# A change to a kernel

A Trainium2 kernel in raw Bass. Each change is traced through the code before it is run; then its result is given, and at the end why.

## The inputs

From the reference program:

~~~python
kernel_name = 'mk_xattn_seq_d4_seqx_r8_132c3b'
~~~

The reference program's inputs, by name, type and shape:

~~~text
x: float32 [16, 56, 256]
ctx_1024: float32 [16, 1500, 128]
pos_1xS: int32 [1, 56]
mask_BxS_ik0: int32 [16, 56]
mask_BxS2_bk0: bool [16, 1500]
L0_xattn_ln_in_w: float32 [256]
L0_xattn_ln_post_attn_w: float32 [256]
L0_xattn_ln_post_cross_w: float32 [256]
L0_xattn_v_qkv: float32 [256, 768]
L0_xattn_l_qkv: float32 [256, 768]
L0_xattn_v_dense: float32 [256, 256]
L0_xattn_l_dense: float32 [256, 256]
L0_xattn_cq_w: float32 [256, 128]
L0_xattn_ckv_w: float32 [128, 256]
L0_xattn_cdense_w: float32 [128, 256]
L0_xattn_v_gate: float32 [256, 688]
L0_xattn_v_up: float32 [256, 688]
L0_xattn_v_down: float32 [688, 256]
L0_xattn_l_gate: float32 [256, 688]
L0_xattn_l_up: float32 [256, 688]
L0_xattn_l_down: float32 [688, 256]
L1_xattn_W_mem: float32 [256, 128]
L1_xattn_W_gate: float32 [256, 512]
L1_xattn_b_gate: float32 [256]
L1_xattn_norm_w: float32 [256]
L2_xattn_ln_q_g: float32 [256]
L2_xattn_ln_q_b: float32 [256]
L2_xattn_Wq: float32 [256, 1024]
L2_xattn_Wkv: float32 [128, 2048]
L2_xattn_Wo: float32 [1024, 256]
L2_xattn_attn_gate: float32 [1]
L2_xattn_ln_ff_g: float32 [256]
L2_xattn_ln_ff_b: float32 [256]
L2_xattn_W1: float32 [256, 1024]
L2_xattn_W2: float32 [1024, 256]
L2_xattn_ff_gate: float32 [1]
L3_xattn_ln_q_g: float32 [256]
L3_xattn_ln_q_b: float32 [256]
L3_xattn_Wq: float32 [256, 1024]
L3_xattn_Wkv: float32 [128, 2048]
L3_xattn_Wo: float32 [1024, 256]
L3_xattn_attn_gate: float32 [1]
L3_xattn_ln_ff_g: float32 [256]
L3_xattn_ln_ff_b: float32 [256]
L3_xattn_W1: float32 [256, 1024]
L3_xattn_W2: float32 [1024, 256]
L3_xattn_ff_gate: float32 [1]
~~~

## The kernel

This version passes the check below. Parts that the changes do not touch are left out, as marked.

~~~python
from contextlib import ExitStack
import numpy as np
import concourse.bass as bass
from concourse import mybir
F32 = mybir.dt.float32
BF16 = mybir.dt.bfloat16
F16 = mybir.dt.float16
I32 = mybir.dt.int32
U8 = mybir.dt.uint8
ALU = mybir.AluOpType
ACT = mybir.ActivationFunctionType
AX_X = mybir.AxisListType.X
P = 128
B, S, D = 16, 56, 256
T = B * S
HT = T // 2
HB = B // 2
KD = D // P
NK, C = 1500, 128
CHUNKS, KT = 4, 3
CK = NK // CHUNKS
TK = CK // KT
HEADS = 16
PAIRS = HEADS // 2
PR = 2 * S
HD0, CHD0, HDX = 16, 8, 64
MLP = 688
MT = (MLP + P - 1) // P
MR = MLP - (MT - 1) * P
# ... lines 30 to 34 left out
GR = P // QG
GC = HEADS // QG * S
# ... lines 37 to 40 left out
UP = 16.0
SHIFT = UP * UP
STACKED = 16 * 3 * QG
QP = 64
VECTORS = ["L0_xattn_ln_in_w", "L0_xattn_ln_post_cross_w", "L0_xattn_ln_post_attn_w", "L1_xattn_b_gate",
           "L1_xattn_norm_w"] + [f"L{n}_xattn_{v}" for n in (2, 3) for v in ("ln_q_g", "ln_q_b", "ln_ff_g", "ln_ff_b")]
T_N, T_S, T_SPREV, T_SPAR, T_E, T_WORD, T_LIST = 0, B, 2 * B, 3 * B, 4 * B, 4 * B + 3, 5 * B + 3
T_END = T_LIST + CHUNKS * B
W_S, W_SPAR, W_FIRST = 3, 10, 17
def constants():
    ident = np.eye(P, dtype=np.float32)
    mean = np.full((P, P), 1.0 / D, np.float32)
# ... lines 53 to 96 left out
class Evacuations:
# ... lines 98 to 100 left out
        self.before = None
    def add(self, tag, engine):
        first = self.before is not None and self.n == self.before[0]
        if first:
            self.order = []
        k = len(self.order)
        old = self.order[k - self.BANKS] if k >= self.BANKS else None
        self.at[tag] = (self.n, k % self.BANKS, engine, self.count[engine] + 1, old, self.before is not None)
        self.order.append(tag)
        self.n += 1
        self.count[engine] += 1
    def loop(self):
        self.before = (self.n, dict(self.count))
    def per_iteration(self, what):
        return self.n - self.before[0] if what == "n" else self.count[what] - self.before[1][what]
def schedule():
# ... lines 117 to 123 stand in the diff
    for h in range(2):
# ... lines 125 to 137 stand in the diff
            ev.add(("down", h, m), "dve")
    for h in range(2):
        ev.add(("q1", h), "act")
    for h in range(2):
        for m in range(KD):
            ev.add(("mc", h, m), "act")
    for h in range(2):
        for m in range(KD):
            ev.add(("mgate", h, m), "act")
    ev.loop()
    for m in range(XT + 1):
        for h in range(2):
            if m < XT:
                ev.add(("q", h, m), "dve")
        if m >= 1:
            for h in range(2):
                for j in range(2):
                    ev.add(("qk", h, 2 * (m - 1) + j), "act")
# ... lines 156 to 165 left out
def half(h):
    return slice(h * HT, (h + 1) * HT)
def build(nc, a, out):
    ctx = ExitStack()
    with ctx:
# ... lines 171 to 173 left out
        def sem(name):
            if name not in sems:
                sems[name] = ctx.enter_context(nc.semaphore(name))
            return sems[name]
        ev = schedule()
# ... lines 179 to 181 left out
        bank = [psum[:, i, :] for i in range(8)]
        const = sb("const", [P, nconst])
        K = {n: const[:, s:e] for n, (s, e) in where.items()}
        ident, mean = K["ident"], K["mean"]
# ... lines 186 to 188 left out
        X = sb("X", [P, KD, T])
        XN = sb("XN", [P, KD, T])
        XA = sb("XA", [P, KD, T])
        XB = sb("XB", [P, KD, T])
        std = sb("std", [P, T])
        vm = sb("vm", [P, T])
# ... lines 195 to 197 left out
        R = sb("R", [P, B * HEADS * S])
# ... lines 199 to 210 left out
        O = [sb(f"O{p}", [P, PAIRS, C]) for p in range(2)]
# ... lines 212 to 214 left out
        ON = [WB[:, (4 + p) * PAIRS * C:(5 + p) * PAIRS * C].rearrange("p (r c) -> p r c", r=PAIRS)
              for p in range(2)]
        rl = [sb(f"rl{p}", [P, PAIRS]) for p in range(2)]
        qkv = R[:, 0:5376].rearrange("p (m t) -> p m t", m=3 * KD)
# ... lines 219 to 221 left out
        s_v = [R[:, o + 2304:o + 2816].rearrange("p (b m d k) -> p b m d k", b=2, m=2, d=2) for o in s_at]
        s_p = [t.rearrange("p (h k) -> p h k", h=HEADS) for t in
               (R[:, 8192:9216], O[0][:, :, :].rearrange("p r c -> p (r c)"))]
        s_pT = [t.rearrange("p (r q) -> p r q", r=PAIRS) for t in
# ... lines 226 to 231 stand in the diff
        m_ctxN = [[t.rearrange("p (t c) -> p t c", c=C) for t in ts] for ts in
                  ([ctxN_all[:, :], m_at[0][:, NK:]], [t[:, NK:] for t in m_at[1:]])]
        z_p = [t[:, 0:HEADS * S] for t in pe_q] + [t[:, :, :].rearrange("p r c -> p (r c)")[:, 0:HEADS * S] for t in O]
        z_v = [t.rearrange("p (t c) -> p t c", t=NT) for t in
               (ctxN_all[:, :], XB[:, :, :].rearrange("p k t -> p (k t)")[:, 0:NT * C])]
        z_sum = [XN[:, k, :] for k in range(2)]
        z_qh = pe_q[0][:, 0:T // 2].bitcast(F16)
        z_ql = pe_q[0][:, T // 2:T].bitcast(F16)
        z_dh, z_dl = (t[:, :, :].rearrange("p k t -> p (k t)").bitcast(F16)
                      .rearrange("p (b h s) -> p b h s", b=B, h=4) for t in (XB, XN))
# ... lines 242 to 274 left out
        rows = R[:, :].rearrange("p (b h s) -> p b h s", b=B, h=HEADS)
        hv = R[:, 0:MT * T].rearrange("p (m t) -> p m t", m=MT)
        hl = R[:, MT * T:2 * MT * T].rearrange("p (m t) -> p m t", m=MT)
        hid = R[:, 0:(FF // P) * T].rearrange("p (m t) -> p m t", m=FF // P)
        def vector(name, k, l=None):
            return vec[:, VECTORS.index(name), k:k + 1]
# ... lines 281 to 290 left out
        def emptied(eng, tag, l=0):
            n, bk, engine, count, old, looped = ev.at[tag]
            if looped:
                count = l * ev.per_iteration(engine) + count
            if looped:
                wait_alone(eng, "emptied_" + engine, count)
            else:
                eng.wait_ge(sem("emptied_" + engine), count)
        def all_emptied(eng, l):
            for engine in ("act", "dve"):
                eng.wait_ge(sem("emptied_" + engine), l * ev.per_iteration(engine) + ev.before[1][engine])
        def take(eng, tag, l=0):
            eng.wait_ge(sem("acc_ready"), product_number(tag, l) + 1)
            return bank[ev.at[tag][1]]
# ... lines 305 to 357 left out
        def _(sp):
            def load(dst, src, name):
                sp.dma_start(dst, src).then_inc(sem(name), 16)
# ... lines 361 to 423 left out
            def attention_weights(l):
                load(x_wq, a["x_wq"][bass.ds(l, 1)].rearrange("o (k p) m -> p (o k) m", p=P), "xatt_in")
                src = a["x_wkT"][bass.ds(l, 1)].rearrange("o (m j d) c -> j d (o m) c", j=2, d=HDX)
                dst = x_wkT.rearrange("p (m j) c -> p m j c", j=2)
# ... lines 428 to 467 left out
            sp.dma_start(out.rearrange("(k p) t -> p k t", p=P), X[:, :, :]).then_inc(sem("out_done"), 16)
            sp.wait_ge(sem("out_done"), 16)
        @block.gpsimd
        def _(pool):
# ... lines 472 to 487 left out
            def stage_tokens(i, p):
                pool.wait_ge(sem("sa_vT"), i + 1)
                for bb in range(2):
                    t0 = i * PR + bb * S
                    for m in range(2):
                        last = nc.gpsimd.tensor_tensor(
# ... lines 494 to 496 left out
                last.then_inc(sem("sa_staged"), 1)
# ... lines 498 to 500 left out
            def attention(x, l, total):
                c = CFG[x]
                n, M, rounds, N = c["pairs"], c["rows"], c["rounds"], c["walks"]
                def clear(b, p):
                    nc.gpsimd.memset(nmax[p][:, 0:n], BIG)
                    nc.gpsimd.memset(lsum[p][:, 0:n], 0.0)
                    nc.gpsimd.memset(O[p][:, 0:n, :], 0.0).then_inc(sem(x + "_clear"), 1)
                def stage(b, p):
# ... lines 509 to 511 left out
                    if n == 1:
                        dst, src = m_q[p][:, :, 0:S], XA[:, 0, bass.ds(b * PR, PR)].rearrange("p (j s) -> p j s", j=2)
                    else:
                        dst, src = pe_q[p][:, 0:n * M], R[:, bass.ds(b * HEADS * S, HEADS * S)]
                    nc.gpsimd.tensor_copy(dst, src).then_inc(sem(x + "_staged"), 1)
                def finish(b, p):
                    pool.wait_ge(sem(x + "_inverse"), l * N + b + 1)
                    wait_alone(pool, x + "_oT", rounds * (l * N + b + 1))
                    nc.gpsimd.tensor_tensor(
                        ON[p][0:M, 0:n, :], O[p][0:M, 0:n, :],
                        rl[p][0:M, 0:n].rearrange("p (h o) -> p h o", o=1).to_broadcast([M, n, C]),
                        ALU.mult).then_inc(sem(x + "_normed"), 1)
# ... lines 524 to 557 left out
            with pool.Fori(0, 2) as l:
                emptied(pool, ("qk", 1, HEADS - 1), l)
                attention("x2", l, total)
        @block.scalar
        def _(act):
# ... lines 563 to 566 left out
            act.sem_inc(sem("sa_out"), 1)
            act.sem_inc(sem("m_rows"), 1)
            act.wait_ge(sem("const_in"), 48)
            nc.scalar.activation(gates[:, :], gates[:, :], ACT.Tanh).then_inc(sem("gates_ready"), 1)
            act.wait_ge(sem("small_clear"), 1)
# ... lines 572 to 578 stand in the diff
                    nc.scalar.activation(std[:, half(h)], bank[6 + h][:, 0:HT], ACT.Sqrt,
                                         bias=eps[:, :]).then_inc(sem(tag + "_std"), 1)
            def copy(tag, dst, l=0, func=ACT.Copy, rows=P, **kw):
                src = take(act, tag, l)
                nc.scalar.activation(dst, src[0:rows, 0:HT], func, **kw).then_inc(sem("emptied_act"), 1)
            def copy_rows(tag, h, head, l=0):
                src = take(act, tag, l)
                nc.scalar.activation(rows[:, HB * h:HB * (h + 1), head, :],
                                     src[:, 0:HT].rearrange("p (b s) -> p b s", b=HB), ACT.Copy)\
# ... lines 588 to 596 stand in the diff
                tokens = lambda m: qkv[:, m:m + 2, bass.ds(i * PR, PR)].rearrange("p m (b s) -> p m b s", b=2)
                nc.scalar.activation(s_q[p][:, :, :, 0:S].rearrange("p b m s -> p m b s"), tokens(0), ACT.Copy)
                for d in range(2):
                    last = nc.scalar.activation(s_v[p][:, :, :, d, 0:S].rearrange("p b m s -> p m b s"), tokens(4),
                                                ACT.Copy)
                last.then_inc(sem("sa_staged_qv"), 1)
            def sa_exps(i, p):
                act.wait_ge(sem("sa_shifted"), i + 1)
                nc.scalar.activation(s_p[p], s_p[p], ACT.Exp, scale=float(HD0) ** -0.5).then_inc(sem("sa_exp"), 1)
            def sa_turned(i, p):
                act.wait_ge(sem("sa_turned"), i + 1 + 2)
                act.wait_ge(sem("sa_ctx"), i + 1)
                for j in range(2):
                    last = nc.scalar.activation(s_pT[p][:, 4 * j:4 * j + 4, :],
                                                bank[3 + j][:, :].rearrange("p (r q) -> p r q", r=4), ACT.Copy)
                last.then_inc(sem("sa_pT"), 1)
            def sa_attended(i):
                act.wait_ge(sem("sa_ctx"), i + 1 + 2)
                dst = XN[:, :, bass.ds(i * PR, PR)].rearrange("p m (b q) -> p m b q", b=2)
                nc.scalar.activation(dst, bank[5][:, 0:4 * S].rearrange("p (b m q) -> p m b q", b=2, m=2), ACT.Copy)\
                    .then_inc(sem("sa_out"), 1)
            def sa_turn(i, p, first=False, last=False, behind=True):
                if behind:
                    sa_stage(i + 2, p)
                if not last:
# ... lines 622 to 626 left out
            emptied(act, ("turn", 1, 3))
            emptied(act, ("qkv", 1, 5))
# ... lines 629 to 633 left out
                sa_turn(2 * i + 1, 1)
                sa_turn(2 * i + 2, 0)
            sa_turn(HB - 3, 1)
            sa_turn(HB - 2, 0, behind=False)
            sa_turn(HB - 1, 1, last=True, behind=False)
# ... lines 639 to 646 stand in the diff
                for k in range(2):
                    act.wait_ge(sem("z_unit"), ALL_UNITS * b + UNITS + k + 1 + 1)
                    nc.scalar.activation(
                        QS[3 * GR:P, :, bass.ds(b, 1), PR * k:PR * (k + 1)].rearrange("p g b n -> p (g b) n"),
                        bank[4 + k][3 * GR:P, 0:2 * GC].rearrange("p (g n) -> p g n", g=QG),
                        ACT.Copy).then_inc(sem("z_shifts"), 1)
            def high_keys(b, c):
# ... lines 654 to 656 left out
                nc.scalar.activation(z_kh[:, c * PC:(c + 1) * PC], bank[7][:, 0:PC], ACT.Copy, scale=UP)\
# ... lines 658 to 669 left out
            def exps(b, t):
# ... lines 671 to 678 left out
                nc.scalar.activation(z_p[t % 4][0:TK, :].rearrange("p (k n) -> p k n", k=2), psum[0:TK, s:s + 2, 0:2 * GC],
                                     ACT.Exp, scale=float(CHD0) ** -0.5 / (UP * UP)).then_inc(sem("z_probs"), 1)
# ... lines 681 to 701 left out
            def attention(x, l, total):
# ... lines 703 to 742 left out
                def finish(b, p):
                    for r in range(rounds):
                        act.wait_ge(sem(x + "_oT"), (l * N + b) * rounds + r + 1 + 2 * rounds)
                        w = per * M
                        dst, src = R[:, bass.ds(b * HEADS * S + r * w, w)], bank[2 + r][:, 0:w]
                        if n == 1:
                            dst = XB[:, 0, bass.ds(b * PR, PR)].rearrange("p (j s) -> p j s", j=2)
                            src = src.rearrange("p (j q) -> p j q", j=2)[:, :, 0:S]
                        nc.scalar.activation(dst, src, ACT.Copy).then_inc(sem(x + "_rows"), 1)
# ... lines 752 to 761 left out
                        rows_of_context(0, 0, f)
                over_walks(act, N, begin, attend)
                finish(N - 1, 1)
            squares("n3", lambda e, h: emptied(e, ("cdense", h, 1)), X)
# ... lines 766 to 775 stand in the diff
            for h in range(2):
                for m in range(KD):
                    copy(("mc", h, m), XA[:, m, half(h)])
            for h in range(2):
                for m in range(KD):
                    copy(("mgate", h, m), XN[:, m, half(h)], func=ACT.Sigmoid, bias=vector("L1_xattn_b_gate", m))
            squares("n4", lambda e, h: e.wait_ge(sem("fused"), h + 1), XN)
# ... lines 783 to 785 left out
            with act.Fori(0, 2) as l:
                squares("nq", lambda e, h: e.wait_ge(sem("nq_centred"), 2 * l + h + 1), XN)
# ... lines 788 to 797 left out
                squares("nf", lambda e, h: e.wait_ge(sem("nf_centred"), 2 * l + h + 1), XN)
                roots("nf", eps5, l)
                for h in range(2):
                    for m in range(FF // P):
                        copy(("ff1", h, m), hid[:, m, half(h)], l, func=ACT.Gelu)
        @block.vector
        def _(dve):
# ... lines 805 to 808 left out
            def then(ins):
                step[1] += 1
                ins.then_inc(sem("dve_step"), 1)
                dve.wait_ge(sem("dve_step"), step[0] + step[1])
            def inc_empty(ins):
                ins.then_inc(sem("emptied_dve"), 1)
            dve.wait_ge(sem("small_clear"), 1)
            dve.wait_ge(sem("masks_in"), 48)
            dve.wait_ge(sem("const_in"), 48)
            is1 = R[:, 0:T]
            then(V.tensor_scalar(is1, ints, 1.0, None, ALU.is_equal))
# ... lines 820 to 825 stand in the diff
                    then(V.reciprocal(std[:, half(h)], std[:, half(h)]))
                    for k in range(KD):
                        last = V.scalar_tensor_tensor(dst[:, k, half(h)], src[:, k, half(h)], vector(w, k),
                                                      std[:, half(h)], ALU.mult, ALU.mult)
                    last.then_inc(sem(tag + "_ready"), 1)
            def by_expert(tag, h):
                for k in range(KD):
                    last = V.tensor_tensor(XA[:, k, half(h)], XN[:, k, half(h)], vm[:, half(h)], ALU.mult)
                then(last)
                for k in range(KD):
                    last = V.tensor_tensor(XB[:, k, half(h)], XN[:, k, half(h)], XA[:, k, half(h)], ALU.subtract)
                last.then_inc(sem(tag), 1)
            def add_to_x(tag, m, h, l=0, gate=None):
                src = take(dve, tag, l)
                if gate is None:
                    inc_empty(V.tensor_tensor(X[:, m, half(h)], X[:, m, half(h)], src[:, 0:HT], ALU.add))
# ... lines 842 to 851 stand in the diff
            dve.wait_ge(sem("onehot_clear"), 1)
            V.tensor_scalar(onehot[0:S, :], posf[0:S, :], K["row"][0:S, :], None, ALU.is_equal)\
                .then_inc(sem("onehot"), 1)
            then(V.tensor_copy(maskf[0:B, :], masku[0:B, :]))
            any4, any1, none, go, place, many = (small[0:B, 0:4], small[0:B, 4:5], small[0:B, 5:6], small[0:B, 6:10],
                                                 small[0:B, 10:14], small[0:B, 14:15])
            then(V.tensor_reduce(any4, maskf[0:B, :].rearrange("p (c k) -> p c k", c=CHUNKS), AX_X, ALU.max))
            then(V.tensor_reduce(any1, any4, AX_X, ALU.max))
            then(V.tensor_scalar(none, any1, -1.0, 1.0, ALU.mult, ALU.add))
            then(V.tensor_scalar(go, any4, none, None, ALU.max))
            then(V.tensor_reduce(many, go, AX_X, ALU.add))
            for c in range(1, CHUNKS):
                then(V.tensor_tensor(place[:, c:c + 1], place[:, c - 1:c], go[:, c - 1:c], ALU.add))
            for j in range(CHUNKS):
                is_j, numbered = small[0:B, 20:24], small[0:B, 24:28]
                then(V.tensor_scalar(is_j, place, float(j), None, ALU.is_equal))
                then(V.tensor_tensor(is_j, is_j, go, ALU.mult))
                for c in range(CHUNKS):
                    last = V.tensor_scalar(numbered[:, c:c + 1], is_j[:, c:c + 1], float(c), None, ALU.mult)
                then(last)
                then(V.tensor_reduce(small[0:B, 16 + j:17 + j], numbered, AX_X, ALU.add))
            then(V.tensor_scalar(maskf[0:B, :], maskf[0:B, :], -1.0, BIG, ALU.add, ALU.mult))
            V.tensor_scalar(biasb[0:B, :], maskf[0:B, :], any1, None, ALU.mult)
            then(V.tensor_scalar(small[:, 30:31], small[:, 4:5], D * float(HDX) ** -0.5, None, ALU.mult))
            V.tensor_scalar(R[:, 13880:13880 + B], ident[:, 0:B], small[:, 30:31], None, ALU.mult)
# ... lines 877 to 885 stand in the diff
                    V.tensor_copy(sinT[:, :], bank[4][:, S:2 * S])
                    V.tensor_copy(anys[:, :], bank[4][:, PR:PR + B])
                    V.tensor_copy(table[0:1, :], bank[5][0:1, 0:T_END]).then_inc(sem("table_ready"), 1)
                    dve.wait_ge(sem("table_ready"), 1)
            bs = lambda t: t[:, :].rearrange("p (o s) -> p o s", o=1).to_broadcast([P, HB, S])
            by_seq = lambda ap: ap.rearrange("p (b s) -> p b s", b=HB)
            for h in range(2):
                for m in range(2 * KD):
                    src = take(dve, ("turn", h, m))
                    V.tensor_tensor(by_seq(XN[:, m % 2, half(h)]), by_seq(src[:, 0:HT]), bs(sinT), ALU.mult)
                    then(V.tensor_tensor(by_seq(qkv[:, m, half(h)]), by_seq(qkv[:, m, half(h)]), bs(cosT), ALU.mult))
                    inc_empty(V.tensor_tensor(qkv[:, m, half(h)], qkv[:, m, half(h)], XN[:, m % 2, half(h)], ALU.add))
# ... lines 898 to 902 left out
            def sa_shift(i, p, count):
                dve.wait_ge(sem("sa_scores"), i + 1)
                dve.wait_ge(sem("sa_turned"), i + 1)
                for m in range(2):
                    last = V.tensor_tensor(s_p[p][:, 8 * m:8 * m + 8, :],
# ... lines 908 to 910 left out
                last.then_inc(sem("sa_masked"), 1)
# ... lines 912 to 914 left out
                V.tensor_tensor(s_p[p], s_p[p], wide(s_mx), ALU.subtract).then_inc(sem("sa_shifted"), 1)
                dve.wait_ge(sem("sa_vT"), i + 1 + 2)
                dve.wait_ge(sem("sa_ctx"), i + 1)
                for j in range(2):
                    src = bank[2][QP * j:QP * j + QP, :].rearrange("p (b r i d) -> p b r i d", b=2, r=PAIRS, i=2)
                    last = V.tensor_copy(s_vbd[p][QP * j:QP * j + QP, :, :, HD0 * j:HD0 * j + HD0], src[:, :, :, j, :])
                last.then_inc(sem("sa_vbd"), 1)
            def sa_divide(i, p, count):
                dve.wait_ge(sem("sa_exp"), i + 1)
                V.tensor_reduce(s_sum, s_p[p], AX_X, ALU.add).then_inc(sem("dve_step"), 1)
                dve.wait_ge(sem("dve_step"), count + 1)
                V.reciprocal(s_inv, s_sum).then_inc(sem("dve_step"), 1)
                dve.wait_ge(sem("dve_step"), count + 2)
                V.tensor_tensor(s_p[p], s_p[p], wide(s_inv), ALU.mult).then_inc(sem("sa_probs"), 1)
# ... lines 929 to 937 left out
            step[0] += HB * SA
            for h in range(2):
                dve.wait_ge(sem("sa_out"), HB // 2 * (h + 1) + 1)
                by_expert("experts2", h)
# ... lines 942 to 948 stand in the diff
            def low_keys(b, c):
                dve.wait_ge(sem("z_kh"), PIECES * b + c + 1)
                V.scalar_tensor_tensor(z_kl[:, c * PC:(c + 1) * PC], bank[7][:, 0:PC], UP, z_kh[:, c * PC:(c + 1) * PC],
                                       ALU.mult, ALU.subtract).then_inc(sem("z_kl"), 1)
# ... lines 953 to 957 left out
            def combine(b):
# ... lines 959 to 961 left out
                V.tensor_scalar(z_max[0:PR, :], z_max[0:PR, :], 1.0 / SHIFT, None, ALU.mult).then_inc(sem("z_max"), 1)
            def diagonal(b):
                dve.wait_ge(sem("z_max"), b + 1)
                dve.wait_ge(sem("z_unit"), ALL_UNITS * b + 1)
                V.tensor_tensor(z_turn[0:PR, :].rearrange("p (r n) -> p r n", r=PAIRS),
                                ident[0:PR, 0:PR].rearrange("p (o n) -> p o n", o=1).to_broadcast([PR, PAIRS, PR]),
                                z_max[0:PR, :].rearrange("p (r o) -> p r o", o=1).to_broadcast([PR, PAIRS, PR]),
                                ALU.mult).then_inc(sem("z_diagonal"), 1)
            def divide(b):
                dve.wait_ge(sem("z_pv"), NT * b + NT + 4)
                for x in range(2):
                    last = V.tensor_tensor(z_own[:, x], bank[6][:, x * GC:(x + 1) * GC].rearrange("p (h s) -> p s h", h=4),
                                           K["quad"].rearrange("p (o h) -> p o h", o=1).to_broadcast([P, S, 4]), ALU.mult)
                last.then_inc(sem("z_divide"), 1)
                dve.wait_ge(sem("z_divide"), 3 * b + 1)
                V.tensor_reduce(z_few, z_own.rearrange("p x s h -> p (x s) h"), AX_X, ALU.add)                    .then_inc(sem("z_divide"), 1)
                dve.wait_ge(sem("z_divide"), 3 * b + 2)
                V.reciprocal(z_few[:, S:2 * S], z_few[:, S:2 * S]).then_inc(sem("z_divide"), 1)
                dve.wait_ge(sem("z_divide"), 3 * b + 3)
                V.tensor_tensor(XA[:, 1, bass.ds(b * S, S)], z_few[:, 0:S], z_few[:, S:2 * S], ALU.mult)                    .then_inc(sem("z_done"), 1)
# ... lines 982 to 997 left out
            for dst, src in ((z_dh, z_qh), (z_dl, z_ql)):
                for h in range(4):
                    last = V.tensor_scalar(dst[:, :, h, :], src.rearrange("p (b s) -> p b s", b=B),
                                           K["quad"][:, h:h + 1], None, ALU.mult)
            last.then_inc(sem("z_split"), 1)
# ... lines 1003 to 1010 left out
            def attention(x, l, total):
# ... lines 1012 to 1014 left out
                def maximum(p, e0, u):
# ... lines 1016 to 1022 left out
                    V.scalar_tensor_tensor(ddec[0:M, q:q + 1], cmax[0:M, q:q + 1], old, old,
                                           ALU.min, ALU.subtract).then_inc(sem(x + "_newmax"), 1)
# ... lines 1025 to 1027 left out
                def add(p, e0, u):
                    g, q, j = e0 * n + u, u % 4, u % n
                    dve.wait_ge(sem(x + "_expd"), g + 1 + 2)
                    dve.wait_ge(sem(x + "_pv"), g + 1 + 2)
                    if n == 1:
                        dve.wait_ge(sem(x + "_added"), g + 4)
                    else:
                        V.tensor_copy(nmax[p][0:M, j:j + 1], nnew[0:M, q:q + 1])
                    V.scalar_tensor_tensor(O[p][0:M, j, :], O[p][0:M, j, :], alpha[0:M, q:q + 1],
                                           bank[6 + u % 2][0:M, 0:C], ALU.mult, ALU.add)
                    V.scalar_tensor_tensor(lsum[p][0:M, j:j + 1], lsum[p][0:M, j:j + 1], alpha[0:M, q:q + 1],
                                           rsum[0:M, q:q + 1], ALU.mult, ALU.add).then_inc(sem(x + "_added"), 1)
# ... lines 1040 to 1042 left out
                def main(b, p, e0, i, word):
                    for u in range(U - 1):
                        if u + 2 < U:
                            maximum(p, e0, u + 2)
                        if u >= 1:
                            add(p, e0, u - 1)
                def tail(b, p, e0, i):
                    add(p, e0, U - 2)
                    add(p, e0, U - 1)
# ... lines 1052 to 1055 left out
                def attend(b, p, before, behind):
                    end = walk(dve, x, b, p, l, total, first, main, tail,
                         lambda: begin(b + 1, 1 - p) if behind else None)
                    dve.wait_ge(sem(x + "_added"), end * n + 4)
                    V.reciprocal(rl[p][0:M, 0:n], lsum[p][0:M, 0:n]).then_inc(sem(x + "_inverse"), 1)
                over_walks(dve, N, begin, attend)
# ... lines 1062 to 1080 stand in the diff
            attention("x1", 0, None)
            for h in range(2):
                for m in range(KD):
                    emptied(dve, ("mgate", h, m))
                    then(V.tensor_tensor(XN[:, m, half(h)], XN[:, m, half(h)], XA[:, m, half(h)], ALU.mult))
                    last = V.tensor_tensor(XN[:, m, half(h)], XN[:, m, half(h)], X[:, m, half(h)], ALU.add)
                last.then_inc(sem("fused"), 1)
            dve.wait_ge(sem("fused"), 2)
            normalise("n4", XN, X, "L1_xattn_norm_w")
# ... lines 1090 to 1095 left out
            with dve.Fori(0, 2) as l:
                step[0], step[1] = start + l * BX, 0
                def layer_norm(tag, g, b):
                    for h in range(2):
                        dve.wait_ge(sem(tag + "_mean"), 2 * l + h + 1)
                        for k in range(KD):
                            last = V.tensor_tensor(XN[:, k, half(h)], X[:, k, half(h)], bank[6 + h][:, 0:HT],
                                                   ALU.subtract)
                        last.then_inc(sem(tag + "_centred"), 1)
                    for h in range(2):
                        dve.wait_ge(sem(tag + "_std"), 2 * l + h + 1)
                        then(V.reciprocal(std[:, half(h)], std[:, half(h)]))
                        for k in range(KD):
                            last = V.tensor_tensor(XN[:, k, half(h)], XN[:, k, half(h)], std[:, half(h)], ALU.mult)
                        then(last)
                        for k in range(KD):
                            last = V.tensor_scalar(XN[:, k, half(h)], XN[:, k, half(h)], xvec(g, k, l), xvec(b, k, l),
                                                   ALU.mult, ALU.add)
                        last.then_inc(sem(tag + "_ready"), 1)
# ... lines 1115 to 1121 left out
                for h in range(2):
                    for m in range(KD):
                        dve.wait_ge(sem("wo_ready"), 4 * l + 2 * h + m + 1)
                        last = V.scalar_tensor_tensor(X[:, m, half(h)], bank[4 + 2 * h + m][:, 0:HT],
                                                      gates[:, bass.ds(2 * l, 1)], X[:, m, half(h)], ALU.mult, ALU.add)
                        last.then_inc(sem("attended"), 1)
# ... lines 1128 to 1132 left out
                emptied(dve, ("ff2", 1, 1), l)
# ... lines 1134 to 1136 left out
        def _(pe):
# ... lines 1138 to 1144 left out
            def product(tag, parts, l=0):
                n, bk, engine, count, old, looped = ev.at[tag]
                if old is not None:
                    emptied(pe, old, l)
                for i, (w, m) in enumerate(parts):
                    mm = pe.matmul(bank[bk][0:w.shape[-1], 0:HT], w, m, start=(i == 0), stop=(i == len(parts) - 1))
# ... lines 1151 to 1165 stand in the diff
            for h in range(2):
                pe.wait_ge(sem("experts1"), h + 1)
                for m in range(3 * KD):
                    product(("qkv", h, m), [(features(w_qkv[:, x, k], m), src[:, k, half(h)])
                                            for x, src in enumerate((XA, XB)) for k in range(KD)])
                if h == 0:
# ... lines 1172 to 1175 left out
                    pe.matmul(bank[4][:, PR:PR + B], mean, R[:, 13880:13880 + B], start=True, stop=True)
                    pe.matmul(bank[5][0:1, 0:T_LIST], small[:, 14:15], K["route"], start=True, stop=False)
                    pe.matmul(bank[5][0:1, T_WORD:T_WORD + B], small[:, 16:17], K["first"], start=False, stop=True)
                    for j in range(CHUNKS):
                        mm = pe.matmul(bank[5][0:1, T_LIST + j * B:T_LIST + (j + 1) * B], small[:, 16 + j:17 + j],
                                       ident[:, 0:B], start=True, stop=True)
                    mm.then_inc(sem("setup_products"), 1)
# ... lines 1183 to 1187 left out
            def sa_scores(i, p):
# ... lines 1189 to 1191 left out
                for m in range(2):
                    for bb in range(2):
                        mm = pe.matmul(bank[m][QP * bb:QP * bb + QP, :], s_q[p][:, bb, m, :],
                                       s_k[p][:, bb, m].rearrange("p h k -> p (h k)"), start=True, stop=True)
                mm.then_inc(sem("sa_scores"), 1)
                pe.wait_ge(sem("sa_vbd"), i + 1)
                for bb in range(2):
                    for m in range(2):
                        o = (2 * bb + m) * P
                        mm = pe.transpose(bank[2][:, o:o + P], s_v[p][:, bb, m].rearrange("p d k -> p (d k)"), ident)
                mm.then_inc(sem("sa_vT"), 1)
            def sa_turned(i, p):
                pe.wait_ge(sem("sa_probs"), i + 1)
                pe.wait_ge(sem("sa_pT"), i + 1)
                for r in range(PAIRS):
                    mm = pe.transpose(bank[3 + r // 4][:, (r % 4) * P:(r % 4 + 1) * P],
                                      s_p[p][:, 2 * r:2 * r + 2, :].rearrange("p h k -> p (h k)"), ident)
                mm.then_inc(sem("sa_turned"), 1)
            def sa_attended(i, p):
# ... lines 1211 to 1213 left out
                for bb in range(2):
                    for r in range(PAIRS):
                        q, o = 32 * (r % 4), (2 * bb + r // 4) * S
                        mm = pe.matmul(bank[5][q:q + 32, o:o + S], s_vbd[p][:, bb, r, :],
                                       s_pT[p][:, r, QP * bb:QP * bb + S], start=True, stop=True)
                mm.then_inc(sem("sa_ctx"), 1)
# ... lines 1220 to 1256 left out
            def values(b, p, c):
# ... lines 1258 to 1261 left out
                for j in range(4):
                    t = 4 * c + j
                    mm = pe.matmul(bank[7][0:TK, j * C:(j + 1) * C], z_ctx[p][:, t * TK:(t + 1) * TK], w_cv,
                                   start=True, stop=True)
                mm.then_inc(sem("z_v"), 1)
# ... lines 1267 to 1284 left out
            def scores(b, p, t):
# ... lines 1286 to 1288 left out
                for g in range(QG):
                    mm = pe.matmul(bank[2 * (t % 2) + g // 2][0:TK, g % 2 * GC:(g % 2 + 1) * GC],
                                   KS[:, p, g, t * TK:(t + 1) * TK],
                                   QS[:, g, bass.ds(b, 1), :].rearrange("p b n -> p (b n)"), start=True, stop=True)
                mm.then_inc(sem("z_scores"), 1)
            def attended(b, p, t):
# ... lines 1295 to 1299 left out
                for g in range(QG):
                    q, cols = slice(g * GR, (g + 1) * GR), slice(g * GC, (g + 1) * GC)
                    mm = pe.matmul(bank[6][q, 0:GC], z_v[p][0:TK, t, q], z_p[t % 4][0:TK, cols],
                                   start=(t == 0), stop=(t == NT - 1))
                if t == NT - 1:
                    pe.wait_ge(sem("z_sums"), SUMS * b + SUMS + SUMS)
                    parts = [z_p[(t - 1) % 4], z_p[t % 4], z_sum[p]]
                    for i, part in enumerate(parts):
                        for g in range(QG):
                            mm = pe.matmul(bank[6][g * GR:(g + 1) * GR, GC:2 * GC], z_ones[0:TK, :],
                                           part[0:TK, g * GC:(g + 1) * GC], start=(i == 0), stop=(i == 2))
                mm.then_inc(sem("z_pv"), 1)
# ... lines 1312 to 1346 left out
            def attention(x, l, total, even, odd):
# ... lines 1348 to 1350 left out
                def scores(b, p, e0, i, u, cid, landed):
# ... lines 1352 to 1355 left out
                    if not c["masked"]:
                        for j in range(2):
                            mm = pe.matmul(bank[u % 2][QP * j:QP * (j + 1), 0:CK], m_q[p][:, j, :],
                                           m_ctxT[p][j][:, u * CK:(u + 1) * CK], start=True, stop=True)
                    else:
                        pe.matmul(bank[u % 2][0:M, 0:CK], pe_q[p][:, j * M:(j + 1) * M], ctxT[p],
                                  start=True, stop=False)
                        mm = pe.matmul(bank[u % 2][0:M, 0:CK],
                                       selb[:, :, :].rearrange("p b m -> p (b m)")[:, bass.ds(b * PR, M)],
                                       biasb[:, bass.ds(cid * CK, CK)], start=False, stop=True)
                    mm.then_inc(sem(x + "_scores"), 1)
                def turn(e0, u):
# ... lines 1368 to 1370 left out
                    for t in range(KT):
                        mm = pe.transpose(bank[4 + u % 2][0:TK, t * M:(t + 1) * M],
                                          probs[u % 2][0:M, t:CK:KT], ident[0:M, 0:M])
                    mm.then_inc(sem(x + "_turned"), 1)
                def attended(p, e0, u):
# ... lines 1376 to 1380 left out
                    for t in range(KT):
                        if not c["masked"]:
                            for j in range(2):
                                q = slice(QP * j, QP * (j + 1))
                                mm = pe.matmul(bank[6 + u % 2][q, 0:C], pT[u % 2][0:TK, t, q],
                                               m_ctxN[p][j][0:TK, u * KT + t, :], start=(t == 0), stop=(t == KT - 1))
                        else:
                            mm = pe.matmul(bank[6 + u % 2][0:M, 0:C], pT[u % 2][0:TK, t, 0:M],
                                           ctxN[p][0:TK, t, :], start=(t == 0), stop=(t == KT - 1))
                    mm.then_inc(sem(x + "_pv"), 1)
# ... lines 1391 to 1399 left out
                def rows_of_context(b, p, f):
# ... lines 1401 to 1404 left out
                    for k in range(4):
                        u, t = (t0 + k) // KT, (t0 + k) % KT
                        mm = pe.transpose(bank[3][0:TK, k * C:(k + 1) * C],
                                          m_ctxT[p][j][:, u * CK + t:(u + 1) * CK:KT], ident)
                    mm.then_inc(sem("m_turned"), 1)
# ... lines 1410 to 1426 left out
                def finish(b, p):
                    wait_alone(pe, x + "_normed", l * N + b + 1)
                    for r in range(rounds):
# ... lines 1430 to 1433 left out
                        mm.then_inc(sem(x + "_oT"), 1)
# ... lines 1435 to 1487 left out
            with pe.Fori(0, 2) as l:
# ... lines 1489 to 1505 left out
                for m in range(XT + 1):
                    if m < XT:
                        for h in range(2):
# ... lines 1509 to 1514 left out
                            mm.then_inc(sem("acc_ready"), 1)
                    if m >= 1:
                        k = m - 1
                        for h in range(2):
                            emptied(pe, ("av", h, k), l)
                            for mo in range(KD):
                                mm = pe.matmul(bank[4 + 2 * h + mo][:, 0:HT], features(x_wo[:, k], mo),
                                               XA[:, k % 2, half(h)], start=(k == 0), stop=(k == XT - 1))
                                if k == XT - 1:
                                    mm.then_inc(sem("wo_ready"), 1)
# ... lines 1525 to 1575 left out
~~~

## The check

Each version is built for the chip and then run in the instruction-level simulator with its race detector on. The run must end, and the outputs must be finite and agree with the reference within bounds. A version can fail by a data race, a semaphore race, a deadlock, NaN or inf, wrong values, a read of memory that it has not written, or a refusal by the build. The simulator fills memory that was never written with NaN and refuses most reads of bytes that still belong to an earlier tile.

## Change 1, to the kernel above

~~~diff
--- before.py
+++ after.py
@@ -117,7 +117,7 @@
     ev = Evacuations()
     for h in range(2):
         for m in range(3 * KD):
-            ev.add(("qkv", h, m), "act" if m % 2 else "dve")
+            ev.add(("qkv", h, m), "dve")
     for h in range(2):
         for m in range(2 * KD):
             ev.add(("turn", h, m), "dve")
@@ -125,13 +125,13 @@
         for m in range(KD):
             ev.add(("dense0", h, m), "dve")
     for h in range(2):
-        ev.add(("cq", h), "act")
+        ev.add(("cq", h), "dve")
     for h in range(2):
         for m in range(KD):
             ev.add(("cdense", h, m), "dve")
     for h in range(2):
         for m in range(MT):
-            ev.add(("gate", h, m), "act")
+            ev.add(("gate", h, m), "dve")
             ev.add(("up", h, m), "dve")
     for h in range(2):
         for m in range(KD):
@@ -226,6 +226,8 @@
                 (R[:, 9216:10240], O[1][:, :, :].rearrange("p r c -> p (r c)"))]
         s_vbd = [t.rearrange("p (b r n) -> p b r n", b=2, r=PAIRS) for t in (R[:, 10240:10752], pe_q[0][:, 0:512])]
         s_mx, s_sum, s_inv = small[:, 0:16], lsum_all[:, 0:16], nmax_all[:, 0:16]
+        sq0 = [t[:, :, :].rearrange("p r c -> p (r c)")[:, 0:T].rearrange("p (k t) -> p k t", k=KD) for t in O]
+        std_v, std_l = (t[:, :, :].rearrange("p r c -> p (r c)")[:, 0:T] for t in O)
         m_q = [t[:, 0:P].rearrange("p (j q) -> p j q", j=2) for t in pe_q]
         m_at = [R[:, o:o + NK + CHUNKS * KT * C] for o in (2 * MT * T, 0, NK + CHUNKS * KT * C)]
         m_ctxT = [[ctxT_all[:, :], m_at[0][:, 0:NK]], [t[:, 0:NK] for t in m_at[1:]]]
@@ -572,7 +574,8 @@
             def squares(tag, ready, src, l=0):
                 for h in range(2):
                     ready(act, h)
-                    nc.scalar.activation(XB[:, :, half(h)], src[:, :, half(h)], ACT.Square).then_inc(sem(tag + "_sq"), 1)
+                    dst = sq0[h] if tag in ("n1", "n2", "n3") else XB[:, :, half(h)]
+                    nc.scalar.activation(dst, src[:, :, half(h)], ACT.Square).then_inc(sem(tag + "_sq"), 1)
             def roots(tag, eps, l=0):
                 for h in range(2):
                     act.wait_ge(sem(tag + "_var"), 2 * l + h + 1)
@@ -588,9 +591,6 @@
                     .then_inc(sem("emptied_act"), 1)
             squares("n1", lambda e, h: e.wait_ge(sem("x_in"), 16), X)
             roots("n1", eps6)
-            for h in range(2):
-                for m in range(1, 3 * KD, 2):
-                    copy(("qkv", h, m), qkv[:, m, half(h)])
             act.sem_inc(sem("sa_pT"), 1)
             def sa_stage(i, p):
                 wait_alone(act, "sa_vT", i + 1)
@@ -639,8 +639,6 @@
             sa_attended(HB - 1)
             squares("n2", lambda e, h: emptied(e, ("dense0", h, 1)), X)
             roots("n2", eps6)
-            for h in range(2):
-                copy(("cq", h), XA[:, 0, half(h)], scale=UP)
             act.sem_inc(sem("z_probs"), 2)
             act.sem_inc(sem("z_shifts"), 2)
             def shifts(b):
@@ -766,10 +764,9 @@
             roots("n3", eps6)
             for h in range(2):
                 for m in range(MT):
-                    if m >= 2:
-                        emptied(act, ("up", h, m - 2))
-                    r = P if m < MT - 1 else MR
-                    copy(("gate", h, m), XN[0:r, m % 2, half(h)], func=ACT.Silu, rows=r)
+                    emptied(act, ("gate", h, m))
+                    g = XN[0:P if m < MT - 1 else MR, m % 2, half(h)]
+                    nc.scalar.activation(g, g, ACT.Silu).then_inc(sem("silu"), 1)
             for h in range(2):
                 copy(("q1", h), XA[:, 0, half(h)], scale=float(D) ** -0.5)
             attention("x1", 0, None)
@@ -820,6 +817,15 @@
             is1v, vmv = is1.rearrange("p (b s) -> p b s", b=B), vm[:, :].rearrange("p (b s) -> p b s", b=B)
             V.tensor_tensor(vmv[:, :, 0:S - 1], is1v[:, :, 0:S - 1], is1v[:, :, 1:S], ALU.mult)
             then(V.memset(vmv[:, :, S - 1:S], 0.0))
+            def weigh(tag, w):
+                for h in range(2):
+                    for k in range(KD):
+                        last = V.tensor_scalar(XN[:, k, half(h)], X[:, k, half(h)], vector(w, k), None, ALU.mult)
+                    last.then_inc(sem(tag + "_ready"), 1)
+            def inverse_roots(tag):
+                for h in range(2):
+                    dve.wait_ge(sem(tag + "_std"), h + 1)
+                    then(V.reciprocal(std[:, half(h)], std[:, half(h)]))
             def normalise(tag, src, dst, w):
                 for h in range(2):
                     dve.wait_ge(sem(tag + "_std"), h + 1)
@@ -842,10 +848,17 @@
                 else:
                     inc_empty(V.scalar_tensor_tensor(X[:, m, half(h)], src[:, 0:HT], gate, X[:, m, half(h)],
                                                      ALU.mult, ALU.add))
-            normalise("n1", X, XN, "L0_xattn_ln_in_w")
+            dve.wait_ge(sem("x_in"), 16)
+            weigh("n1", "L0_xattn_ln_in_w")
             for h in range(2):
                 dve.wait_ge(sem("n1_ready"), h + 1)
                 by_expert("experts1", h)
+            inverse_roots("n1")
+            def leave(h, m):
+                src = take(dve, ("qkv", h, m))
+                inc_empty(V.tensor_tensor(qkv[:, m, half(h)], src[:, 0:HT], std[:, half(h)], ALU.mult))
+            for m in range(4):
+                leave(0, m)
             dve.wait_ge(sem("pool_clear"), 1)
             then(V.tensor_scalar(posf[0:S, :], posi[0:S, :], float(S - 1), 0.0, ALU.min, ALU.max))
             V.memset(onehot[:, :], 0.0).then_inc(sem("onehot_clear"), 1)
@@ -877,9 +890,8 @@
             V.tensor_copy(selb[:, :, :], ident[:, 0:B].rearrange("p (b o) -> p b o", o=1).to_broadcast([P, B, PR]))\
                 .then_inc(sem("table_parts"), 1)
             for h in range(2):
-                for m in range(0, 3 * KD, 2):
-                    src = take(dve, ("qkv", h, m))
-                    inc_empty(V.tensor_copy(qkv[:, m, half(h)], src[:, 0:HT]))
+                for m in range(4 if h == 0 else 0, 3 * KD):
+                    leave(h, m)
                 if h == 0:
                     dve.wait_ge(sem("setup_products"), 1)
                     V.tensor_copy(cosT[:, :], bank[4][:, 0:S])
@@ -942,7 +954,12 @@
             for h in range(2):
                 for m in range(KD):
                     add_to_x(("dense0", h, m), m, h)
-            normalise("n2", X, XN, "L0_xattn_ln_post_cross_w")
+            weigh("n2", "L0_xattn_ln_post_cross_w")
+            inverse_roots("n2")
+            for h in range(2):
+                src = take(dve, ("cq", h))
+                inc_empty(V.scalar_tensor_tensor(XA[:, 0, half(h)], src[:, 0:HT], UP, std[:, half(h)],
+                                                 ALU.mult, ALU.mult))
             dve.sem_inc(sem("z_done"), 2)
             dve.sem_inc(sem("z_unit_used"), 2)
             V.tensor_copy(z_toslot, K["toslot"].rearrange("p (e n) -> p e n", e=2)).then_inc(sem("z_toslot"), 1)
@@ -1062,19 +1079,25 @@
             for h in range(2):
                 for m in range(KD):
                     add_to_x(("cdense", h, m), m, h)
-            normalise("n3", X, XN, "L0_xattn_ln_post_attn_w")
+            emptied(dve, ("cdense", 1, 1))
+            weigh("n3", "L0_xattn_ln_post_attn_w")
             for h in range(2):
                 dve.wait_ge(sem("n3_ready"), h + 1)
                 by_expert("experts3", h)
+            inverse_roots("n3")
+            then(V.tensor_tensor(std_v, std[:, :], vm[:, :], ALU.mult))
+            then(V.tensor_tensor(std_l, std[:, :], std_v, ALU.subtract))
             for h in range(2):
                 for m in range(MT):
                     r = P if m < MT - 1 else MR
+                    g = XN[0:r, m % 2, half(h)]
+                    src = take(dve, ("gate", h, m))
+                    inc_empty(V.tensor_tensor(g, src[0:r, 0:HT], std[0:r, half(h)], ALU.mult))
                     src = take(dve, ("up", h, m))
-                    emptied(dve, ("gate", h, m))
-                    g = XN[0:r, m % 2, half(h)]
+                    dve.wait_ge(sem("silu"), MT * h + m + 1)
                     then(V.tensor_tensor(g, g, src[0:r, 0:HT], ALU.mult))
-                    then(V.tensor_tensor(hv[0:r, m, half(h)], g, vm[0:r, half(h)], ALU.mult))
-                    inc_empty(V.tensor_tensor(hl[0:r, m, half(h)], g, hv[0:r, m, half(h)], ALU.subtract))
+                    V.tensor_tensor(hv[0:r, m, half(h)], g, std_v[0:r, half(h)], ALU.mult)
+                    inc_empty(V.tensor_tensor(hl[0:r, m, half(h)], g, std_l[0:r, half(h)], ALU.mult))
             for h in range(2):
                 for m in range(KD):
                     add_to_x(("down", h, m), m, h)
@@ -1151,15 +1174,16 @@
                 mm.then_inc(sem("acc_ready"), 1)
             def features(w, m, width=P):
                 return w[:, m * P:m * P + width]
-            def average(tag, what, src, ready, l=0):
+            def average(tag, what, src, ready, l=0, sq=None):
                 for h in range(2):
                     ready(h)
                     for k in range(KD):
-                        mm = pe.matmul(bank[6 + h][:, 0:HT], mean, src[:, k, half(h)], start=(k == 0),
+                        mm = pe.matmul(bank[6 + h][:, 0:HT], mean, sq[h][:, k] if sq else src[:, k, half(h)], start=(k == 0),
                                        stop=(k == KD - 1))
                     mm.then_inc(sem(tag + what), 1)
             def variance(tag, l=0):
-                average(tag, "_var", XB, lambda h: pe.wait_ge(sem(tag + "_sq"), 2 * l + h + 1))
+                average(tag, "_var", XB, lambda h: pe.wait_ge(sem(tag + "_sq"), 2 * l + h + 1), l,
+                        sq0 if tag in ("n1", "n2", "n3") else None)
             pe.wait_ge(sem("const_in"), 48)
             variance("n1")
             pe.wait_ge(sem("qkv_in"), 32)
~~~

### Trace

1. The diff, hunk by hunk.
- `schedule()`: `qkv`, `cq` and `gate` all move to the `dve` count.
- New names: `sq0[h]` over `O[h]`, `std_v` over `O[0]`, `std_l` over `O[1]`.
- `squares`: for n1, n2, n3 it writes `sq0[h]` instead of `XB`.
- ScalarE loses its `qkv` copies and `cq` copies; `gate` becomes an in-place Silu on `XN` with semaphore `silu`.
- VectorE gains `weigh` (writes `XN` from `X`) and `inverse_roots` (`std`).
- n1: `weigh`, experts, `inverse_roots`, then `leave` (writes `qkv`), four of them before the setup work.
- n2: `weigh`, `inverse_roots`, two `cq` evacuations into `XA`.
- n3: a wait, `weigh`, experts, `inverse_roots`, `std_v`, `std_l`, and a new gate/up loop.
- TensorE: `average` takes `sq`; `variance` passes `sq0`.

2. Shapes of the new names. T = 16*56 = 896 and HT = 448. `O[p]` is 8*128 = 1024 fp32 per partition, so `[:,0:T]` fits, and k=2 gives [P, 2, 448]. The source `src[:, :, half(h)]` is [P, 2, 448], which matches, and `sq[h][:, k]` is [P, 448], a legal moving operand into a bank. `std_v` and `std_l` are [P, 896] and are sliced by `half(h)`. No new memory is allocated.

3. Does the order of increments on `emptied_dve` still match the schedule? For `qkv`, the schedule lists (0,0..5), (1,0..5). VectorE does `leave(0, m)` for m 0..3, later (0,4), (0,5), then (1,0..5), all before `turn`. For `cq`, the order is dense0, cq, cdense in both. For the MLP (MT = 6, MR = 48), the schedule is gate, up per m, and the loop increments once at the gate evacuation and once at the `hl` write. The counts agree; ScalarE's count falls by the same copies that were removed.

4. Could n1 deadlock? `inverse_roots("n1")` waits for `n1_std` at 1 and 2. ScalarE's `squares` needs only `x_in`; `variance` needs `n1_sq`; `roots` needs `n1_var`. None of these needs VectorE's later work. `weigh("n1")` has its own `dve.wait_ge(sem("x_in"), 16)`. `by_expert` waits `n1_ready`, which `weigh` raises, before reading `XN`. Experts write `XB` while ScalarE squares into `O`, so those two no longer meet. `leave` reads `std` after the `then` in `inverse_roots`, and reads its bank after `take`. Whether the R columns written early by `leave` carry other setup data depends on lines left out.

5. Does the gate loop hold? Trip h=0, m=0: VectorE writes `g` and increments; ScalarE's `emptied(act, ("gate", 0, 0))` releases Silu; `silu` reaches 1; VectorE waits for MT*0+0+1 = 1. Trip h=0, m=5: the wait is 6, with rows 0:48. Trip h=1, m=5: the wait is 6+5+1 = 12, and ScalarE makes twelve increments. The product into `g` goes through `then`, so both readers for `hv` and `hl` see it. At m+2 `g` is rewritten by VectorE behind the `then` of trip m+1, whose `dve_step` wait covers the reads of trip m. `std_v` is followed by `then` before `std_l` reads it, and `inverse_roots("n3")` implies both variance products finished, so `O` may be overwritten there. The clear of `O` for x1 by the pool sits behind lines left out.

6. Now the source of each `weigh`. `weigh` reads `X[:, k, half(h)]`, h and k in order (0,0), (0,1), (1,0), (1,1), and contains no wait. At n1 the `x_in` wait covers it. At n3 the line `emptied(dve, ("cdense", 1, 1))` covers the VectorE writes of `X` by `add_to_x`. What covers n2?

7. At n2 the printed sequence is `add_to_x(("dense0", h, m), m, h)` for four tags and then directly `weigh("n2", "L0_xattn_ln_post_cross_w")`. `add_to_x` with no gate is `inc_empty(V.tensor_tensor(X[:, m, half(h)], ...))`: it increments `emptied_dve` on completion, but VectorE does not wait for it. The removed `normalise` started with `dve.wait_ge(sem(tag + "_std"), h + 1)`; that wait followed `squares("n2", lambda e, h: emptied(e, ("dense0", h, 1)), X)` on ScalarE, the variance and the root, so it proved that half's `X` writes had finished. It has left the path before the read, because `inverse_roots("n2")` now comes after `weigh`.

8. Could another wait order it? The only waits among the four additions are in `take`: `acc_ready` for products of dense0. Such a wait could imply the completion of one of the four additions only through `product`'s `emptied(pe, old, l)`, where `old` is the tag `BANKS` places earlier. The last write, `X[:, 1, half(1)]` from (dense0, 1, 1), has no `take` after it before `weigh`: the `cq` take comes later. So the fourth pair of instructions, `weigh` at (1,1), reads it only three VectorE instructions after its writer with no semaphore between.

9. Does queue order suffice on VectorE? The Trainium skill's VectorE page says the flush after each op is not a data-visibility fence, and that a same-engine read after write needs ordering such as a semaphore; it also lists an intervening op as having removed the staleness measured. That concerns observed values. The kernel itself orders every other such pair explicitly: `then` waits on `dve_step`, and `dve.wait_ge(sem("fused"), 2)` precedes `normalise("n4", ...)`. For the race detector, a write to `X` and the read of the same bytes have no wait between them.

10. The remaining n2 lines: `cq` waits its product and reads `std` after `then`; `XA` was read by dense0 products whose `acc_ready` VectorE already took. ScalarE's squares and VectorE's `weigh` both only read `X`. These close.

11. Weighing. Counts, shapes, the `silu` handshake and the `O` aliasing hold in what is printed. The fault is the unordered VectorE read of `X` at `weigh("n2")`, present on every schedule, where n1 and n3 each got a wait. Values would most likely still come out right, so the forecast is that the race detector reports it: a data race on `X`.

Verdict before the run: it fails with a data race (chance of passing: 8 in 100).

### Result

The version failed with a data race.

~~~text
RaceCondition: Single-core race (core 0)
READ(X) without proper synchronization with prior op WRITE(X) which is DVE instruction #183, but this READ is only synchronized with DVE instructions through #182.
Prior Instruction I-3871 : DVE TensorTensor wait:S[acc_ready]>=21 out=[dt.float32@X_set:[[1792, 128], [1, 448]]] in=[dt.float32@X_set:[[1792, 128], [1, 448]], dt.float32@psum_set:[[4096, 128], [1, 448]]] op=AluOpType.add  update:S[emptied_dve]++1
Current Instruction I-3878 : DVE TensorScalarPtr out=[dt.float32@XN_set:[[1792, 128], [1, 448]]] in=[dt.float32@X_set:[[1792, 128], [1, 448]], dt.float32@vec_set+2:[[26, 128], [1, 1]]] op0=AluOpType.mult reverse0=False op1=AluOpType.bypass reverse1=False apply_transpose=False is_tensor_scalar_addr=False is_scalar_tensor_tensor=False is_tensor_tensor_scan=False negate_second_output=False 
~~~

## Trying a fix

Steps 7 and 8 found it. The message's pair is the first one: #183 writes X[:, 0, half(0)] under acc_ready>=21 (dense0, 0, 0), and I-3878 is the first `weigh("n2")` read. Waiting for (dense0, 1, 1), count 24 of emptied_dve, covers all four.

~~~diff
--- before.py
+++ after.py
@@ -955,4 +955,5 @@
                 for m in range(KD):
                     add_to_x(("dense0", h, m), m, h)
+            emptied(dve, ("dense0", 1, 1))
             weigh("n2", "L0_xattn_ln_post_cross_w")
             inverse_roots("n2")
~~~

The wait sits after all the increments that it counts, twelve for qkv, eight for turn and four for dense0, so it can always be met and orders every X write before weigh. No count or space changes. The remaining risk is a second fault hidden so far: the Pool's clear of O for x1 stands behind left-out lines and might meet the squares or std_v and std_l. A pass is more likely than that. Chance of passing: 73 in 100.

The patched version passed the check.

The pass confirms that, in the simulator, the wait orders all four additions before `weigh("n2")`; the patched version was not run on a chip. It cures the fault with a real completion wait. The wait counts twenty-four increments, of which the four additions are the last. `weigh` of half 0 also waits for the additions of half 1, as it already does at n3. The forecast's worry about the Pool's clear of `O` was a guess at left-out lines, and no race showed there.

## Why change 1 failed

The rule is the checker's: a VectorE read of bytes that an earlier VectorE instruction wrote needs a wait or an explicit drain that proves the write complete, and an increment on the writer is neither.

Before the change, the `std` wait in `normalise` supplied it through the squares, the variance and the root. `inverse_roots` now waits only after the read.

Three VectorE instructions stand between each write and its read. The Trainium skill's VectorE page reports that one removed the measured staleness, so harm on a chip is unclear (not run).

The trace in hindsight. The trace reached the cause; steps 6 to 8 decided it, with step 7 finding the wait that left with `normalise`.

Step 8 is false in "reads it only three VectorE instructions after its writer": three stand between, so the read is the fourth after it. The same step followed the (1,1) pair, while the message names the (0,0) pair, also four apart.

Step 9's "orders every other such pair explicitly" rests partly on left-out lines.

The result adds to step 8 that the later `take` waits do not cover even the first addition. Steps 4 and 5 left open the R columns and the pool's clear of `O`, behind left-out lines. The patched version keeps those parts of the change and passes, which shows no fault there in the simulator.

To carry over. When a VectorE read is moved ahead of a semaphore wait, list which earlier VectorE writes that wait proved finished, and find another completion wait for each. Queue order and an increment on the writer do not satisfy the checker.
